# Deferred "y" accumulation and its write-back timing for outer product 7 in the final Strassen-Winograd stage

A Trainium2 kernel in Tile, reviewed for correctness before it was run.

## The reference

~~~python
import numpy as np
import jax
import jax.numpy as jnp
def _softmax(x, axis=-1):
    return jax.nn.softmax(x, axis=axis)
def _gelu(x):
    return jax.nn.gelu(x, approximate=True)
def _silu(x):
    return jax.nn.silu(x)
def _sigmoid(x):
    return jax.nn.sigmoid(x)
def _layernorm(x, axis=-1, eps=1e-05):
    m = jnp.mean(x, axis=axis, keepdims=True)
    v = jnp.var(x, axis=axis, keepdims=True)
    return (x - m) / jnp.sqrt(v + eps)
def _scatter_add(tgt, idx, src, axis=0):
    return tgt.at[idx].add(src)
def _segment_sum(src, seg, n):
    return jax.ops.segment_sum(src, seg, n)
kernel_name = 'mk_prb_d1_jaxref_r4_306c30'
def setup_inputs(seed: int=0):
    np.random.seed(seed)
    _w = jnp.asarray
    def _L0_attn_setup():
        import jax, jax.numpy as jnp
        import numpy as np
        import math
        NH, NKV, D = (32, 8, 128)
        def _alibi_slopes(n):
            cp2 = 2 ** math.floor(math.log2(n))
            base = 2.0 ** (-8.0 / cp2)
            slopes = base ** np.arange(1, cp2 + 1, dtype=np.float32)
            if cp2 != n:
                extra_base = 2.0 ** (-4.0 / cp2)
                extra = extra_base ** np.arange(1, 1 + 2 * (n - cp2), 2, dtype=np.float32)
                slopes = np.concatenate([slopes, extra])
            return slopes.astype(np.float32)
        key = jax.random.key(seed)
        k1, k2, k3 = jax.random.split(key, 3)
        B, S, H = (4, 256, 1024)
        qkv_out = NH * D + 2 * NKV * D
        return {'hidden_states': jax.random.normal(k1, (B, S, H), jnp.float32) * 0.02, 'w_qkv': jax.random.normal(k2, (H, qkv_out), jnp.float32) * 0.02, 'w_o': jax.random.normal(k3, (NH * D, H), jnp.float32) * 0.02}
    _L0_attn_in = _L0_attn_setup()
    def _L0_ffn_setup():
        import jax, jax.numpy as jnp
        import numpy as np
        RANKS = (8, 16, 32, 64)
        TOPK = 1
        SCALING = 1.0 / 4
        key = jax.random.key(seed)
        ks = jax.random.split(key, 7)
        D_IN, D_OUT, MAX_R, N_RANKS = (1024, 1024, 64, len(RANKS))
        B_, S_ = (4, 512)
        return {'hidden_states': jax.random.normal(ks[0], (B_, S_, D_IN), jnp.float32), 'W': jax.random.normal(ks[1], (D_OUT, D_IN), jnp.float32) * 0.02, 'b': jax.random.normal(ks[2], (D_OUT,), jnp.float32) * 0.02, 'A': jax.random.normal(ks[3], (MAX_R, D_IN), jnp.float32) * 0.02, 'B': jnp.zeros((D_OUT, MAX_R), jnp.float32) + jax.random.normal(ks[4], (D_OUT, MAX_R), jnp.float32) * 0.02, 'gate_w': jax.random.normal(ks[5], (N_RANKS, D_IN), jnp.float32) * 0.02, 'gate_b': jax.random.normal(ks[6], (N_RANKS,), jnp.float32) * 0.02}
    _L0_ffn_in = _L0_ffn_setup()
    _d = {'L0_attn_hidden_states': _L0_attn_in['hidden_states'], 'L0_attn_w_qkv': _L0_attn_in['w_qkv'], 'L0_attn_w_o': _L0_attn_in['w_o'], 'L0_ffn_W': _L0_ffn_in['W'], 'L0_ffn_b': _L0_ffn_in['b'], 'L0_ffn_A': _L0_ffn_in['A'], 'L0_ffn_B': _L0_ffn_in['B'], 'L0_ffn_gate_w': _L0_ffn_in['gate_w'], 'L0_ffn_gate_b': _L0_ffn_in['gate_b']}
    _x0 = _d['L0_attn_hidden_states']
    _d['L0_attn_hidden_states'] = jax.random.normal(jax.random.fold_in(jax.random.key(seed), 1), (4, 512, 1024), dtype=_x0.dtype)
    del _x0
    return _d
def reference(L0_attn_hidden_states, L0_attn_w_qkv, L0_attn_w_o, L0_ffn_W, L0_ffn_b, L0_ffn_A, L0_ffn_B, L0_ffn_gate_w, L0_ffn_gate_b):
    def _L0_attn_ref(hidden_states, w_qkv, w_o):
        import jax, jax.numpy as jnp
        import numpy as np
        import math
        NH, NKV, D = (32, 8, 128)
        def _alibi_slopes(n):
            cp2 = 2 ** math.floor(math.log2(n))
            base = 2.0 ** (-8.0 / cp2)
            slopes = base ** np.arange(1, cp2 + 1, dtype=np.float32)
            if cp2 != n:
                extra_base = 2.0 ** (-4.0 / cp2)
                extra = extra_base ** np.arange(1, 1 + 2 * (n - cp2), 2, dtype=np.float32)
                slopes = np.concatenate([slopes, extra])
            return slopes.astype(np.float32)
        B, S, H = hidden_states.shape
        G = NH // NKV
        scale = D ** (-0.5)
        qkv = hidden_states @ w_qkv
        q = qkv[..., :NH * D].reshape(B, S, NKV, G, D)
        k = qkv[..., NH * D:NH * D + NKV * D].reshape(B, S, NKV, D)
        v = qkv[..., NH * D + NKV * D:].reshape(B, S, NKV, D)
        scores = jnp.einsum('bqhgd,bkhd->bhgqk', q, k) * scale
        slopes = jnp.asarray(_alibi_slopes(NH)).reshape(NKV, G)
        pos = jnp.arange(S)
        rel = pos[:, None] - pos[None, :]
        sqrt_dist = jnp.sqrt(jnp.maximum(rel, 0).astype(jnp.float32))
        bias = -slopes[:, :, None, None] * sqrt_dist
        bias = jnp.where(rel[None, None] >= 0, bias, -jnp.inf)
        attn = jax.nn.softmax(scores + bias[None], axis=-1)
        out = jnp.einsum('bhgqk,bkhd->bqhgd', attn, v).reshape(B, S, NH * D)
        return out @ w_o
    def _L0_ffn_ref(hidden_states, W, b, A, B, gate_w, gate_b):
        import jax, jax.numpy as jnp
        import numpy as np
        RANKS = (8, 16, 32, 64)
        TOPK = 1
        SCALING = 1.0 / 4
        bsz, seq, d_in = hidden_states.shape
        out = jnp.einsum('bsd,od->bso', hidden_states, W) + b
        x = hidden_states.reshape(-1, d_in)
        scores = x @ gate_w.T + gate_b
        probs = jax.nn.softmax(scores, axis=-1)
        routing_weights, selected = jax.lax.top_k(probs, TOPK)
        routing_weights = routing_weights / jnp.sum(routing_weights, axis=-1, keepdims=True)
        lora_outputs = jnp.stack([x @ A[:r, :].T @ B[:, :r].T for r in RANKS], axis=1)
        sel = jnp.take_along_axis(lora_outputs, selected[:, :, None], axis=1)
        final = jnp.sum(sel * routing_weights[:, :, None], axis=1)
        return out + final.reshape(bsz, seq, -1)
    x = L0_attn_hidden_states
    xn = _layernorm(x, axis=-1)
    x = x + _L0_attn_ref(xn, L0_attn_w_qkv, L0_attn_w_o) + _L0_ffn_ref(xn, L0_ffn_W, L0_ffn_b, L0_ffn_A, L0_ffn_B, L0_ffn_gate_w, L0_ffn_gate_b)
    return x
_drawn_inputs = setup_inputs
def setup_inputs(seed=0):
    import zlib
    import numpy as np
    out = dict(_drawn_inputs(seed))
    spreads = {}
    factors = {'L0_ffn_b': 3.562, 'L0_ffn_gate_b': 25.518}
    for name, (base, spread) in spreads.items():
        noise = np.random.default_rng([zlib.crc32(name.encode()), seed]).standard_normal(out[name].shape)
        drawn = base * np.exp(spread * noise) if base else spread * noise
        out[name] = jnp.asarray(drawn.astype(out[name].dtype))
    for name, factor in factors.items():
        out[name] = (out[name] * factor).astype(out[name].dtype)
    return out
~~~

## The kernel before

This version passed the check below.

Parts that the change does not touch are left out, as marked.

~~~python
from collections import deque
from contextlib import ExitStack
import numpy as np
import concourse.bass as bass
import concourse.tile as tile
from concourse import mybir
from concourse.bass import ds, ts
from concourse.masks import make_identity
from concourse._compat import with_exitstack
F32 = mybir.dt.float32
AF = mybir.ActivationFunctionType
ALU = mybir.AluOpType
AX = mybir.AxisListType
PE = mybir.EngineType.PE
SP = mybir.EngineType.SP
DVE = mybir.EngineType.DVE
POOL = mybir.EngineType.Pool
P = 128
NH, NKV, D = 32, 8, 128
G = NH // NKV
RANKS = (8, 16, 32, 64)
NR = len(RANKS)
RMAX = RANKS[-1]
EPS = 1e-5
FAR = 2.0e37
BIG = 3.4e38
def alibi_slopes():
    base = 2.0 ** (-8.0 / NH)
    return [float(s) for s in base ** np.arange(1, NH + 1, dtype=np.float32)]
OUTER = (1, 2, 6, 5, 3, 7, 4)
PROJECTED = (1, 2, 6, 3, 7, 4, 5)
MIDDLE = (1, 2, 3, 6, 7, 4, 5)
SLOT = {1: 0, 7: 1, 2: 2, 4: 3, 5: 4, 6: 5, 3: 6}
SUMMED = {5: 0, 7: 1, 4: 2, 6: 3}
@with_exitstack
def kernel_body(
# ... lines 37 to 42 left out
    b: bass.AP,
    at: bass.AP,
    bt: bass.AP,
    gate_wt: bass.AP,
    gate_b: bass.AP,
    out: bass.AP,
):
    nc = tc.nc
    B, S, H = x.shape
    DOUT = wt.shape[1]
    NC = H // P
    HC = NC // 2
    NT = S // P
    NP = B // 2
    HS = S // 2
    SCALE = D ** -0.5
    KB = 5
# ... lines 60 to 64 left out
    def pool(name, **kw):
        return tc.tile_pool(name=name, bufs=1, reuse_waits="tile", **kw)
    const = ctx.enter_context(tc.tile_pool(name="const", bufs=1))
    dram = ctx.enter_context(tc.tile_pool(name="scratch", bufs=1, space=bass.MemoryType.DRAM))
    ident = const.tile([P, P], F32, tag="ident", name="ident")
    make_identity(nc, ident)
    eps = const.tile([P, 1], F32, tag="eps", name="eps")
    nc.gpsimd.memset(eps, EPS)
    warm = const.tile([P, 1], F32, tag="warm", name="warm")
    nc.scalar.activation(warm, eps, AF.Sqrt)
    def scratch(name, shape):
        return dram.tile(shape, F32, tag=name, name=name)
# ... lines 77 to 83 left out
    m_d = {i: scratch(f"m{i}", [P, 4, 2 * KB, HS]) for i in OUTER}
    c_d = {
        (n, r, c): scratch(f"c{n}_{r}{c}", [P, 2, NP, HS])
        for n in ("u", "w", "v", "y") for r in range(2) for c in range(2)
    }
    def add(eng, dst, u, v):
        return eng.tensor_tensor(dst, u, v, ALU.add)
    def sub(eng, dst, u, v):
        return eng.tensor_tensor(dst, u, v, ALU.subtract)
    def sums_a(eng, s1, s2, s3, s4, a11, a12, a21, a22):
        add(eng, s1, a21, a22)
        sub(eng, s3, a11, a21)
        sub(eng, s2, s1, a11)
# ... lines 97 to 106 left out
    class Inner:
        def __init__(self, name, bank, tmp, mult, into, base=None, after=None, late=None, begun=None):
            self.__dict__.update(
                name=name, bank=bank, tmp=tmp, mult=mult, into=into, base=base, after=after,
                late=late, begun=begun,
            )
        def read(self, dst, src, row, col):
            if self.base is None:
                nc.scalar.copy(dst, src)
            else:
                add(nc.vector, dst, src, self.base(row, col))
        def last(self, row, col, src, other):
            dst = self.into(row, col)
            add(nc.vector, dst, src, other)
            self.done(row, col)
        def done(self, row, col):
# ... lines 123 to 172 left out
    def rotation(**kinds):
        turn = {k: 0 for k in kinds}
        def bank(kind, name):
            k = kinds[kind][turn[kind] % len(kinds[kind])]
            turn[kind] += 1
            return psum.tile([P, S], F32, tag=f"bank{k}", name=f"p{kind}_{name}")
        return bank
    def normalise(xr, xn, t):
        st = stats.tile([P, 2, 6], F32, tag="bn", name=f"bn_{t}")
# ... lines 182 to 184 left out
        mv = stats.tile([P, 2], F32, tag="mv", name=f"mv_{t}")
        nc.vector.bn_aggr(mv, st)
        rstd = stats.tile([P, 1], F32, tag="rstd", name=f"rstd_{t}")
# ... lines 188 to 190 left out
        off = stats.tile([P, 1], F32, tag="off", name=f"off_{t}")
# ... lines 192 to 204 left out
    def low_rank(bank, t, chunk):
        bi = t // NT
        if t % NT == 0:
            us[bi] = stats.tile([P, NT, RMAX + NR], F32, tag="us", name=f"us_{bi}")
# ... lines 209 to 214 left out
    def route(bi):
        u = us.pop(bi)
        shape = [P, NT, NR]
        def small(tag, n=NR):
            return stats.tile([P, NT, n], F32, tag=tag, name=f"{tag}_{bi}", bufs=1)
        lg, pr, red, inv, top = small("lg"), small("pr"), small("red", 1), small("inv", 1), small("top", 1)
        nc.vector.tensor_tensor(
            lg, u[:, :, RMAX:], gb.unsqueeze(1).to_broadcast(shape), ALU.add
        )
        nc.vector.tensor_reduce(red, lg, AX.X, ALU.max)
# ... lines 225 to 227 left out
        yield
        nc.vector.tensor_reduce(red, pr, AX.X, ALU.add)
        nc.vector.reciprocal(inv, red)
        nc.vector.tensor_tensor(pr, pr, inv.to_broadcast(shape), ALU.mult)
# ... lines 232 to 257 left out
    def masked(bank, bi, u, umT):
        tr = bank("tr", f"u_{bi}")
        for t in range(NT):
            nc.tensor.transpose(tr[:RMAX, ts(t, P)], u[:, t, :RMAX], ident)
        nc.gpsimd.memset(umT[RMAX : RMAX + 1], 1.0)
        nc.scalar.copy(umT[:RMAX], tr[:RMAX])
    def project(attention):
# ... lines 265 to 267 left out
        with pool("a") as sb, tc.tile_pool(name="stats", bufs=2, reuse_waits="tile") as stats:
            ag = stats.tile([P, NC, RMAX + NR], F32, tag="ag", name="ag", bufs=1)
            gb = stats.tile([P, NR], F32, tag="gb", name="gb", bufs=1)
# ... lines 271 to 285 left out
            def buf(tag, name):
                where = ar if tag in ("w0", "x11", "xi1", "x12", "xi2") else sb
                return where.tile([P, *sizes[tag]], F32, tag=tag, name=name, bufs=counts.get(tag, 1))
# ... lines 289 to 303 left out
            NS = len(sets) // NP
# ... lines 305 to 320 left out
            class Pair:
# ... lines 322 to 325 left out
                def home(self, k):
                    i = {11: 1, 12: 2, 22: 4, 21: 7}.get(k, k)
                    self.X[k] = self.XO[i] = buf(PLACES[i], f"x{k}_{self.p}")
                    return self.X[k]
# ... lines 330 to 332 left out
                def put_by(self, i):
# ... lines 334 to 343 left out
                    yield
                def outer(self, k, engs):
                    x = self.X
                    for c in range(HC):
                        e = engs[c]
                        if k == 5:
                            add(e, x[5][:, c], x[21][:, c], x[22][:, c])
                        elif k == 7:
                            sub(e, x[21][:, c], x[11][:, c], x[21][:, c])
# ... lines 353 to 357 left out
                def inner(self, i, eng):
# ... lines 359 to 364 left out
                    self.XI[i] = {m: operand_a(m, a11, a12, a22, s) for m in range(1, 8)}
                    add(eng, s[0], a21, a22)
                    yield
                    sub(eng, s[1], s[0], a11)
# ... lines 369 to 371 left out
                    sub(eng, s[3], a12, s[1])
                    self.ready.add(i)
                    yield
            PLACES = {1: "x11", 2: "x12", 7: "x21", 4: "x22", 5: "xo5", 6: "xo6", 3: "xo3"}
            pairs = [Pair(0), Pair(1)]
            V, GP = nc.vector, nc.gpsimd
            W, TO = {}, {}
# ... lines 379 to 395 left out
            def inner_w(st, i):
# ... lines 397 to 401 left out
                t = [t[:, k] for k in range(4)]
                sums_b(nc.gpsimd, *t, b11, b12, b21, b22)
                return {m: operand_b(m, b11, b21, b22, t) for m in range(1, 8)}
            inner = {}
# ... lines 406 to 411 left out
            def item(st, i, acc):
# ... lines 413 to 415 left out
                XI = pairs[p].XI
                def mult(m, dst, start):
                    for c in range(2):
# ... lines 419 to 421 left out
                        )
                base = None if i in (1, 5) else "u"
                new = {1: "u", 3: "v", 5: "r"}.get(i)
                res = {2: (0, 0), 4: (1, 0)}.get(i)
                if new:
                    acc[new] = r4(f"{new}_{n}")
                dst = r4(f"c_{n}") if res else acc[new or "u"]
                left = [4]
                def store(t, row, col, wait):
                    in_while(wait, lambda: put(t, row, col))
                def put(t, row, col):
# ... lines 433 to 437 left out
                def after(row, col):
                    left[0] -= 1
                    if i == 5:
                        for k, place in (("v", (0, 1)), ("u", (1, 1))):
                            q, r = quarter(acc[k], row, col), quarter(dst, row, col)
                            if left[0]:
                                add(GP, q, q, r)
                            else:
                                in_while(2, lambda q=q, r=r: add(GP, q, q, r))
                                store(acc[k], *place, 14)
                    elif res and left[0] == 0:
                        store(dst, *res, 3)
                b_t = acc.get(base)
                return Inner(
                    n, bank, tmp, mult,
                    lambda row, col: quarter(dst, row, col),
                    (lambda row, col: quarter(b_t, row, col)) if base else None,
                    after,
                )
# ... lines 457 to 460 left out
            OWN = (3, 5, 7, 9, 14, 18, 22, 26)
# ... lines 462 to 493 left out
            def need_w(st, i):
                while i not in TO.get(st, {}):
                    do(weights)
            def need(pair, i):
# ... lines 498 to 533 left out
            def tile_of_second(t):
# ... lines 535 to 563 left out
                yield from pause(4)
                add(V, high, low, high)
                yield
                sub(V, low, xf_t[:, :HC], low)
# ... lines 568 to 584 left out
            def weights_put_by(turn):
                def load(key):
                    w = buf(f"wr{turn}", "wr_" + "_".join(str(k) for k in key))
                    if len(key) == 3:
                        kp, e, j = key
                        v = w.rearrange("p (k c) n -> p k c n", k=2)
# ... lines 591 to 606 left out
                def busy(eng):
                    held = pace[2] > pace[4] if eng is GP else own_sums()
                    return held or taken.get(eng, -9) > pace[2] - 2
                yield from pause(9 * turn)
                for n in range(turn, len(pieces), 3):
                    key, eng = pieces[n], (GP, V)[n % 2]
                    if len(key) == 2 and key[1] in SUMMED:
                        while not put_by >= {(key[0], e, j) for e in range(2) for j in range(2)}:
                            yield
# ... lines 616 to 623 left out
                    yield from pause(4)
                    if len(key) == 3:
                        kp, e, j = key
                        dst = t_d[:, :, e, j, kp]
# ... lines 628 to 630 left out
                    pin(nc.sync.dma_start(out=dst, in_=w))
                    put_by.add(key)
                    yield from pause(6)
            def once(f, *args):
# ... lines 635 to 639 left out
            def hand_over(a, b, i):
                soon.append(pause(2))
                soon.append(once(b.take, i))
                at = PROJECTED.index(i)
                if at:
                    soon.append(b.inner(PROJECTED[at - 1], V))
                if i == 5:
                    soon.extend([pause(6), b.inner(5, V)])
# ... lines 648 to 650 left out
            def stream():
# ... lines 652 to 656 left out
                bring(4, flat(homes[2])[:, :H])
                nc.sync.dma_start(out=ag[:, :, :RMAX], in_=at.rearrange("(c p) r -> p c r", p=P))
                nc.sync.dma_start(out=ag[:, :, RMAX:], in_=gate_wt.rearrange("(c p) r -> p c r", p=P))
                bring(5, flat(homes[2])[:, H:])
                nc.gpsimd.dma_start(out=gb, in_=gate_b.partition_broadcast(P))
                for t, k in ((6, "xi7"), (7, "xi4")):
                    bring(t, buf(k, f"in_{k}").rearrange("p a b c -> p (a b c)")[:, :H])
# ... lines 664 to 679 left out
                for st in sets[:2]:
# ... lines 681 to 683 left out
                    if st == sets[0]:
# ... lines 685 to 687 left out
                        for k in (5, 6):
                            soon.append(a.outer(k, (V, V, V, V)))
                        soon.append(a.inner(6, V))
                        soon.extend(ranks_of_first(NT + t) for t in range(NT))
                later.extend([pause(9), routing(0), routing(1)])
                for j in (3, 7, 4, 5):
                    if j in (3, 7):
                        soon.append(a.outer(j, (V, V, V, V)))
                    soon.append(a.inner(j, GP if j == 4 else V))
                later.extend(a.put_by(j) for j in OUTER)
# ... lines 698 to 703 left out
                for k, st in enumerate(sets):
                    if k + 1 < len(sets) and sets[k + 1] not in W:
                        in_while(4, lambda k=k: W.update({sets[k + 1]: load_w(sets[k + 1])}))
                    if k > 1:
# ... lines 708 to 710 left out
                    for i in PROJECTED:
# ... lines 712 to 718 left out
                        pace[3] = k > 0 and k not in (NS - 1, NS)
                        pace[4] = pace[2] + {1: 0, 5: 4}.get(i, 9)
                        if k == len(sets) - 1 and i == 3:
                            done_first.__exit__(None, None, None)
                            attention()
                        nxt = PROJECTED[PROJECTED.index(i) + 1 :][:1]
                        if nxt:
                            in_while(4, lambda st=st, j=nxt[0]: ahead(st, j))
                        elif k < len(sets) - 1:
                            in_while(4, lambda k=k: ahead(sets[k + 1], 1 if k else 6))
                        yield item(st, i, accs[st])
# ... lines 730 to 741 left out
    def attend(front, begin):
        early = pool("bq", side="right")
        with ExitStack() as stack:
# ... lines 745 to 753 left out
            def buf(tag, name):
                where = sq if tag in queries else sb
                return where.tile([P, *sizes[tag]], F32, tag=tag, name=name, bufs=counts.get(tag, 1))
# ... lines 757 to 768 left out
            dist = buf("dist", "dist")
            nc.gpsimd.iota(
                dist, [[-1, S]], base=S - P, channel_multiplier=1,
                allow_small_or_imprecise_dtypes=True,
            )
            nc.vector.tensor_scalar_max(dist, dist, 0.0)
            nc.scalar.activation(dist, dist, AF.Sqrt)
            nc.gpsimd.affine_select(
                out=dist, in_=dist, compare_op=ALU.is_ge, fill=FAR,
                base=S - P, pattern=[[-1, S]], channel_multiplier=1,
            )
            def distances(u):
# ... lines 781 to 792 left out
            def scores(u, i):
# ... lines 794 to 796 left out
                tot = sb.tile([P, G], F32, tag=f"tot{i}", name=f"tot_{m}", bufs=2)
                pr = PR[u, i] = buf(f"p{i}", f"p_{m}")
                for g in range(G):
# ... lines 800 to 803 left out
                    low = sb.tile([P, 1], F32, tag=f"low{g}", name=f"low_{m}_{g}", bufs=2)
                    nc.vector.tensor_tensor_reduce(
                        pr[:, g], sc[:, :n], bias[p, h][:, g, S - n :], -SCALE, BIG,
                        ALU.add, ALU.min, low,
                    )
                    nc.scalar.activation(
# ... lines 810 to 812 left out
                for g in range(G):
                    nc.gpsimd.tensor_scalar(
                        pr[:, g], pr[:, g], tot[:, g : g + 1], 1.0, ALU.mult, ALU.mult
                    )
            PT, OS = {}, {}
# ... lines 818 to 837 left out
            def outer_sums(p, h, tokens=slice(0, S)):
# ... lines 839 to 843 left out
                sums_a(
                    nc.vector if (p, h) == last else nc.gpsimd, t[:, 0], t[:, 1], a[2], t[:, 2], *a
                )
                return o[1], OS[p, h]
            def middle_sums(p, h, which, of, t, kept):
                g = len(which)
                a = t.rearrange("p (g e) (r k) -> p g e r k", g=g, r=2) if of == "o" else t.rearrange(
                    "p g e (r k) -> p g e r k", r=2
                )
                a11, a12, a21, a22 = [a[:, :, e, r] for r in range(2) for e in range(2)]
                n = f"{p}_{h}_{which[0]}"
                m = buf("ot", f"ot_{n}")[:, : (3 + kept) * g].rearrange("p (s g) k -> p s g k", g=g)
                s1, s2, s4 = [m[:, k] for k in range(3)]
                s3 = m[:, 3] if kept else a21
                eng = nc.gpsimd if of == "o" and not kept else nc.vector
                kb, kp = divmod(h + 2, KB)
                queue = nc.gpsimd if (p, h) == last and not kept else nc.sync
                d = [s_d[i][:, :, p, kb, kp] for i in which]
                if kept:
                    for k in range(g):
                        nc.sync.dma_start(out=d[k][:, 0:4:2], in_=a[:, k, :, 0])
                        nc.sync.dma_start(out=d[k][:, 3], in_=a[:, k, 1, 1])
                pin(add(eng, s1, a21, a22))
                yield
                pin(sub(eng, s2, s1, a11))
# ... lines 869 to 872 left out
                for k in range(g):
                    if kept:
                        nc.sync.dma_start(out=d[k][:, 1], in_=s3[:, k])
                    else:
# ... lines 877 to 901 left out
            for n, u in enumerate(units):
                p, h, bi = u
                nxt = units[n + 1] if n + 1 < len(units) else None
                after = units[n + 2] if n + 2 < len(units) else None
                if after:
                    load(after)
                if n == len(units) - 6:
                    front[0]()
                if not nxt:
# ... lines 911 to 941 left out
                weigh(u, 0)
                if n == len(units) - 2:
                    while beside:
                        aside(beside, 1)
# ... lines 946 to 960 left out
    QUARTERS = [(0, 0), (0, 1), (1, 0), (1, 1)]
    order = [(i, m) for i in OUTER for m in MIDDLE]
    pin = tc.keep_in_program_order
    class Operands:
# ... lines 965 to 970 left out
        def load(self, r, f, near=None):
# ... lines 972 to 974 left out
            t = self.a[r, f] = home.tile([P, KB, HS], F32, tag=tag, name=f"{tag}_{self.n}")
# ... lines 976 to 979 left out
        def load_weights(self):
            i, m = self.i, self.m
            w = self.third.tile([P, 2 * KB, HS], F32, tag="w" + "xyz"[self.n % 3], name=f"w_{self.n}")
# ... lines 983 to 994 left out
        def tokens(self, k):
            a, s = self.a, self.s
            if k != 3:
                home, n = (self.home, 1) if k == 1 else (self.homes[2], 2)
                s[k] = home.tile([P, KB, HS], F32, tag=f"s{k}", name=f"s{k}_{self.n}", bufs=n)
            if k == 1:
                pin(add(nc.vector, s[1], a[1, 0], a[1, 1]))
            elif k == 2:
                pin(sub(nc.vector, s[2], s[1], a[0, 0]))
# ... lines 1004 to 1008 left out
        def weights(self, k):
            b, t = self.b, self.t
            home, n = (self.home, 1) if k < 3 else (self.homes[2], 2)
            t[k] = home.tile([P, KB, P], F32, tag=f"t{k}", name=f"t{k}_{self.n}", bufs=n)
            u, v = {
                1: (b[0, 1], b[0, 0]), 2: (b[1, 1], t[1]), 3: (b[1, 1], b[0, 1]),
                4: (b[1, 0], t.get(2)),
            }[k]
            pin(sub(nc.vector if self.n == 1 and k > 2 else nc.gpsimd, t[k], u, v))
        def steps(self, m, bk, start):
            a, b, s, t = self.a, self.b, self.s, self.t
            x = a.get({1: (0, 0), 2: (0, 1), 4: (1, 1)}.get(m))
            if x is None:
                x = s[{3: 4, 5: 1, 6: 2, 7: 3}[m]]
            w = {1: b[0, 0], 2: b[1, 0], 3: b[1, 1]}.get(m)
            if w is None:
                w = t[{4: 4, 5: 1, 6: 2, 7: 3}[m]]
# ... lines 1026 to 1036 left out
    class Plain:
        late = None
        def __init__(self, name, bank, ops, into, base, after, begun):
            self.__dict__.update(
                name=name, bank=bank, ops=ops, into=into, base=base, after=after, begun=begun
            )
        def quarter(self, kind, row, col):
            bk = self.begun.get((row, col))
            if bk is None:
                bk = self.bank(kind, f"{self.name}_{row}{col}")
                for _ in self.ops.plain(row, col, bk):
                    pass
            dst = self.into(row, col)
            if self.base is None:
                nc.scalar.copy(dst, bk)
            else:
                add(nc.vector, dst, bk, self.base(row, col))
            self.after(row, col)
        def m1(self):
# ... lines 1056 to 1065 left out
    RANKED = {2: (0, 0), 3: (0, 1), 7: (1, 1), 4: (1, 2)}
    def finish(sb, homes, ops, begun):
        bank_of = rotation(c=(3, 0), d=(2, 4), a=(5, 1), tr=(6, 7))
        def bank(kind, name):
            t = bank_of(kind, name)
            return t if kind == "tr" else t[:, :HS]
        def tmp(tag, name):
            return sb.tile([P, HS], F32, tag=tag, name=f"{tag}_{name}", bufs=2)
        def r4(name, tag="r4"):
            return sb.tile([P, 2, NP, HS], F32, tag=tag, name=name, bufs={"r4": 8, "u": 2}[tag])
        def quarter(t, row, col):
            return t[:, col, row]
        for tags, shape, n in (
            ("x", [NP, 2, HS], 4), ("btb", [DOUT], 1), ("um", [NP, S], 1), ("lw", [12, P], 1),
            ("r4", [2, NP, HS], 8), ("t4", [KB, P], 2), ("u", [2, NP, HS], 2),
            ("m1 m5 m6", [HS], 2), ("wz", [2 * KB, HS], 1), ("sa10z sa11z", [KB, HS], 1),
            ("s2 s4", [KB, HS], 2), ("t3", [KB, P], 2),
        ):
            for tag in tags.split():
                rank = tag in ("btb", "um", "lw")
                sb.tile([RMAX + 1 if rank else P, *shape], F32, tag=tag, name=f"lay_{tag}", bufs=n)
        low = {}
        def of(n):
            if n not in ops:
                ops[n] = Operands(n, homes)
            return ops[n]
        def low_rank(i):
            row, col = RANKED[i]
            if "b" not in low:
                t = low["b"] = sb.tile([RMAX + 1, DOUT], F32, tag="btb", name="btb")
                nc.sync.dma_start(out=t[:RMAX, :], in_=bt)
                nc.sync.dma_start(out=t[RMAX : RMAX + 1, :], in_=b.unsqueeze(0))
            if low.get("row") != row:
                low["row"] = row
                u = low["u"] = sb.tile([RMAX + 1, NP, S], F32, tag="um", name=f"um_{i}")
                for p in range(NP):
                    nc.sync.dma_start(out=u[:, p], in_=um_d[2 * p + row])
            if low.get("col") != col:
                low["col"] = col
                w = low["w"] = sb.tile(
                    [RMAX + 1, 12, P], F32, tag="lw", name=f"lw_{i}"
                )[:, :9].rearrange("p (a b) k -> p a b k", b=3)
                c = [
                    low["b"][:, ts(j, S)].rearrange("p (a b k) -> p a b k", a=2, b=2) for j in range(2)
                ]
                if col == 2:
                    pin(sub(nc.gpsimd, w[:, :2, :2], c[0], c[1]))
                else:
                    nc.scalar.copy(w[:, :2, :2], c[col])
                pin(sub(nc.gpsimd, w[:, 2, :2], w[:, 0, :2], w[:, 1, :2]))
                pin(sub(nc.gpsimd, w[:, :, 2], w[:, :, 0], w[:, :, 1]))
        leaving, stored, now = deque(), [], [0]
        def send():
            for s in [s for s in stored if s[0] <= now[0]]:
                stored.remove(s)
                s[1]()
        def store(dst, src, wait=3):
            stored.append((
                now[0] + wait, lambda: pin(nc.scalar.dma_start(out=dst, in_=src))
            ))
        def rows(t, p, row, col, r, c):
            at = (2 * p + row) * NT + 2 * r
            return t[:, at : at + 2, ds(col * S + c * HS, HS)]
        def leave(t, where, wait=None):
            n = "_".join(str(k) for k in where)
            x_t = sb.tile([P, NP, 2, HS], F32, tag="x", name=f"x_{n}", bufs=4)
            def arrive():
                for p in range(NP):
                    pin(nc.scalar.dma_start(out=x_t[:, p], in_=rows(xf, p, *where)))
            stored.append((now[0], arrive))
            def turn(p):
                tr = bank("tr", f"f_{n}_{p}").rearrange("p (a b k) -> p a b k", a=2, b=2)
                for k in range(2):
                    for j in range(2):
                        nc.tensor.transpose(tr[:, k, j], t[:, j, p, ts(k, P)], ident)
                y = x_t[:, p].rearrange("p a (b k) -> p a b k", b=2)
                pin(add(nc.vector, y, tr, y))
                store(rows(outf, p, *where), x_t[:, p], 1)
            if wait is None:
                return turn
            for p in range(NP):
                leaving.append((now[0] + wait, lambda p=p: turn(p)))
        BASE = {2: "u", 6: "u", 5: "w", 3: "v", 4: "y"}
        KEPT = {1: "u", 6: "w", 5: "v"}
        PLACE = {2: (0, 0), 3: (0, 1), 4: (1, 0)}
        def taken(name, i, r, c):
            t = r4(f"{name}_{i}_{r}{c}")
            pin(nc.sync.dma_start(out=t, in_=c_d[name, r, c]))
            return t
        class Outer:
            def __init__(self, i):
                self.i, self.base, self.t, self.given = i, BASE.get(i), {}, {}
            def prefetch(self, m):
                for at in {2: [(0, 0)], 3: [(0, 1)], 4: [(1, 0)], 7: [(1, 1)]}.get(m, []):
                    if self.base:
                        self.given[at] = taken(self.base, self.i, *at)
                for at in {2: [(0, 0)], 4: [(1, 0)], 5: [(0, 1), (1, 1)]}.get(m, []):
                    if self.i == 7:
                        self.given[at] = [taken(k, 7, *at) for k in "wv"]
            def done(self, at, t):
                i = self.i
                if i in KEPT:
                    store(c_d[(KEPT[i], *at)], t)
                elif i in PLACE:
                    leave(t, (*PLACE[i], *at), 3)
                else:
                    y, v = self.given.pop(at)
                    pin(add(nc.gpsimd, y, y, t))
                    store(c_d[("y", *at)], y)
                    pin(add(nc.gpsimd, v, v, t))
                    leave(v, (1, 1, *at), 7)
        def item(n, outer):
            i, m = order[n]
            name = f"{i}_{m}"
            o = ops[n]
            t = outer.t
            has = outer.base is not None
            base = None
            if m == 1:
                dst = t["u"] = r4(f"u_{i}", "u")
            elif m in (6, 7):
                dst = base = t["u"]
            elif m == 3 and has:
                dst = base = outer.given.pop((0, 1))
            else:
                dst = r4(f"x_{name}")
                if m in (2, 4):
                    base = t["u"]
            t[m] = dst
            left = [4]
            final = n == len(order) - 1
            def after(row, col):
                left[0] -= 1
                if final:
                    if left[0] == 3:
                        u = t["u"]
                        pin(add(nc.gpsimd, u, u, outer.given.pop((1, 1))))
                        turns = [leave(t[3], (*PLACE[i], 0, 1)), leave(u, (*PLACE[i], 1, 1))]
                        for w, p, f in ((3, 0, 0), (4, 0, 1), (4, 1, 0), (4, 1, 1)):
                            leaving.append((now[0] + w, lambda p=p, f=turns[f]: f(p)))
                    q = quarter(dst, row, col)
                    for acc, eng in ((t[3], nc.vector), (t["u"], nc.gpsimd if left[0] else nc.vector)):
                        a = quarter(acc, row, col)
                        pin(add(eng, a, a, q))
                    return
                if left[0]:
                    return
                if m in (2, 4):
                    at = {2: (0, 0), 4: (1, 0)}[m]
                    if has:
                        pin(add(nc.gpsimd, dst, dst, outer.given.pop(at)))
                    outer.done(at, dst)
                elif m == 6:
                    pin(add(nc.gpsimd, t[3], t[3], dst))
                elif m == 5:
                    pin(add(nc.vector, t[3], t[3], dst))
                    outer.done((0, 1), t[3])
                    pin(add(nc.gpsimd, dst, dst, t["u"]))
                    if has:
                        pin(add(nc.gpsimd, dst, dst, outer.given.pop((1, 1))))
                    outer.done((1, 1), dst)
            def into(row, col):
                return quarter(dst, row, col)
            def base_of(row, col):
                return quarter(base, row, col)
            if n == 0:
                return Plain(name, bank, o, into, None, after, begun)
            def mult(l, bk, start):
                if i in RANKED and m in RANKED and l in RANKED:
                    (_, _), (r, c), (p, d) = RANKED[i], RANKED[m], RANKED[l]
                    nc.tensor.matmul(
                        bk, low["w"][:, c, d], low["u"][:, p, ts(r, HS)], start=start, stop=False,
                        skip_group_check=True,
                    )
                    start = False
                for _ in o.steps(l, bk, start):
                    pass
            return Inner(name, bank, tmp, mult, into, base_of if base is not None else None, after)
        def beside(n, slot):
            if n + 1 < len(order):
                nxt = of(n + 1)
                {1: lambda: n and (nxt.tokens(1), nxt.weights(1)), 2: lambda: (nxt.tokens(2), n and nxt.weights(2)),
                 3: lambda: nxt.weights(3), 4: lambda: (nxt.tokens(4), nxt.weights(4)),
                 5: lambda: nxt.tokens(3)}.get(slot, lambda: None)()
            if n + 2 < len(order):
                o = of(n + 2)
                {2: lambda: o.load(1, 0), 3: lambda: (o.load(1, 1), o.load_weights()),
                 4: lambda: o.load(0, 0), 6: lambda: o.load(0, 1)}.get(slot, lambda: None)()
            now[0] += 1
            send()
            if leaving and leaving[0][0] <= now[0]:
                leaving.popleft()[1]()
        outers = {}
        prev = None
        for n, (i, m) in enumerate(order):
            if m == 1:
                outers[i] = Outer(i)
                if i in RANKED:
                    low_rank(i)
            if n + 1 < len(order) and order[n + 1][1] != 1:
                outers[i].prefetch(order[n + 1][1])
            it = item(n, outers[i])
            it.m1()
            beside(n, 1)
            it.m5()
            beside(n, 2)
            if prev is not None:
                prev.m4()
            beside(n, 3)
            for slot, step in ((4, it.m6), (5, it.m3), (6, it.m2), (7, it.m7)):
                step()
                beside(n, slot)
            prev = it
        prev.m4()
        while leaving or stored:
            now[0] += 9
            send()
            if leaving:
                leaving.popleft()[1]()
    psum = ctx.enter_context(pool("psum", space=bass.MemoryType.PSUM))
    homes, begun = [], {}
    ops = {n: None for n in range(2)}
    def lay(home, k):
        for tag, shape in (
            ("w" + k, [2 * KB, HS]), ("sa00", [KB, HS]), ("sa01", [KB, HS]), (f"sa10{k}", [KB, HS]),
            (f"sa11{k}", [KB, HS]), ("s1", [KB, HS]), ("t1", [KB, P]), ("t2", [KB, P]),
        ):
            home.tile([P, *shape], F32, tag=tag, name=f"lay_{tag}_{k}")
    def bring(n, *parts):
        if ops[n] is None:
            ops[n] = Operands(n, homes)
        for rc in parts:
            if rc == "w":
                ops[n].load_weights()
            else:
                ops[n].load(*rc)
    def second_home(o):
        homes.append(ctx.enter_context(pool("c1b", side="right")))
        lay(homes[1], "y")
        ops[0].load(1, 1, o[:, 0, :HS])
        bring(1, (0, 0), (1, 0))
        ops[1].load(1, 1, o[:, 1, :HS])
        bring(1, "w", (0, 1))
    def begin():
        bank = rotation(a=(0,), b=(1,))
        for kind, rc in (("a", (0, 0)), ("b", (0, 1))):
            begun[rc] = bank(kind, "begun")[:, :HS]
            yield from ops[0].plain(*rc, begun[rc])
    with tc.manual_schedule(engines={PE, SP}):
        attention = attend(
            (
                lambda: bring(0, "w", *QUARTERS[:3]), second_home,
# ... lines 1318 to 1330 left out
def kernel(**inputs):
# ... lines 1332 to 1334 left out
    from concourse.bass_utils import run_bass_kernel_spmd as _run
    given = {k: np.asarray(v) for k, v in inputs.items()}
    ordered = [
        ("x", given["L0_attn_hidden_states"]),
        ("w_qkv", given["L0_attn_w_qkv"]),
        ("w_o", given["L0_attn_w_o"]),
        ("wt", given["L0_ffn_W"].T),
        ("b", given["L0_ffn_b"]),
        ("at", given["L0_ffn_A"].T),
        ("bt", given["L0_ffn_B"].T),
        ("gate_wt", given["L0_ffn_gate_w"].T),
        ("gate_b", given["L0_ffn_gate_b"]),
    ]
    nc = _bacc.Bacc("TRN2", target_bir_lowering=False, num_devices=1)
    arrays, args = {}, []
    for name, a in ordered:
        a = np.ascontiguousarray(a)
        arrays[f"in_{name}_dram"] = a
        args.append(
            nc.dram_tensor(f"in_{name}_dram", a.shape, _mybir.dt.from_np(a.dtype), kind="ExternalInput").ap()
        )
    shape = given["L0_attn_hidden_states"].shape
    args.append(
        nc.dram_tensor("out_0_dram", shape, _mybir.dt.from_np(np.dtype("float32")), kind="ExternalOutput").ap()
# ... lines 1359 to 1364 left out
~~~

## The change

When a block of outer product 7 is complete, it must be added into a "v" tile that leaves for the output and into a "y" tile that goes back to scratch DRAM for outer product 4. The change puts the "v" additions first, so that blocks bound for the output leave one slot sooner. The "y" additions are collected in `self.kept` and performed by `keep()`. Their stores are spaced further out on the Activation DMA queue, in proportion to how many are pending, so that the Pool additions finish before the queue reaches them.

~~~diff
--- before.py
+++ after.py
@@ -1153,9 +1153,9 @@
             pin(nc.sync.dma_start(out=t, in_=c_d[name, r, c]))
             return t
         class Outer:
             def __init__(self, i):
-                self.i, self.base, self.t, self.given = i, BASE.get(i), {}, {}
+                self.i, self.base, self.t, self.given, self.kept = i, BASE.get(i), {}, {}, []
             def prefetch(self, m):
                 for at in {2: [(0, 0)], 3: [(0, 1)], 4: [(1, 0)], 7: [(1, 1)]}.get(m, []):
                     if self.base:
                         self.given[at] = taken(self.base, self.i, *at)
@@ -1169,12 +1169,16 @@
                 elif i in PLACE:
                     leave(t, (*PLACE[i], *at), 3)
                 else:
                     y, v = self.given.pop(at)
+                    pin(add(nc.gpsimd, v, v, t))
+                    leave(v, (1, 1, *at), 6)
+                    self.kept.append((at, y, t))
+            def keep(self):
+                for at, y, t in self.kept:
                     pin(add(nc.gpsimd, y, y, t))
-                    store(c_d[("y", *at)], y)
-                    pin(add(nc.gpsimd, v, v, t))
-                    leave(v, (1, 1, *at), 7)
+                    store(c_d[("y", *at)], y, 4 * len(self.kept))
+                self.kept.clear()
         def item(n, outer):
             i, m = order[n]
             name = f"{i}_{m}"
             o = ops[n]
@@ -1214,8 +1218,9 @@
                     at = {2: (0, 0), 4: (1, 0)}[m]
                     if has:
                         pin(add(nc.gpsimd, dst, dst, outer.given.pop(at)))
                     outer.done(at, dst)
+                    outer.keep()
                 elif m == 6:
                     pin(add(nc.gpsimd, t[3], t[3], dst))
                 elif m == 5:
                     pin(add(nc.vector, t[3], t[3], dst))
@@ -1223,8 +1228,9 @@
                     pin(add(nc.gpsimd, dst, dst, t["u"]))
                     if has:
                         pin(add(nc.gpsimd, dst, dst, outer.given.pop((1, 1))))
                     outer.done((1, 1), dst)
+                    outer.keep()
             def into(row, col):
                 return quarter(dst, row, col)
             def base_of(row, col):
                 return quarter(base, row, col)
~~~

## The check

The check is the build for the chip, then a run in the instruction-level simulator with its race detector on. The run must end, and the outputs must be finite and agree with the reference within bounds. The ways it can end:

A. it passes
B. a data race: two accesses to the same memory (SBUF, PSUM or DRAM) that nothing orders, a PSUM bank conflict among them
C. a semaphore race: a wait that different increments can meet, or an increment or clear that is not ordered with a wait and can change what the wait sees
D. deadlock or hang: instructions wait on each other for ever, whether the build finds the cycle, the simulator stops, or the run times out
E. NaN or inf turns up in an output or on the way
F. wrong values: finite, but they differ from the reference by more than the check allows
G. a read of memory that was never written or still holds another tile's data, or an access out of bounds
H. the build refuses the kernel: no space, an operand or instruction that the hardware rules do not allow, or a check of the builder such as low-precision accumulation
I. the chip stops the program with an error

## The review, before the run

The changed branch of `done` runs only for `i == 7`, since 1, 6 and 5 are in `KEPT` and 2, 3 and 4 are in `PLACE`. `OUTER` puts 7 directly before 4, and `BASE[4]` is `"y"`. So the consumer of these stores is the very next outer product.

**DRAM `c_d["y", r, c]`.** The only writer is `keep()`, through `store`, which defers the DMA to a later `send()`. The only reader is `taken("y", 4, ...)`, issued at once on `nc.sync` by `prefetch`. Tile orders accesses in the order they are traced, so each deferred store must be emitted before its `prefetch`. Nothing else enforces that.

The slots count as follows. `beside` adds one to `now` and runs seven times per item. `prev.m4()` runs after `beside(n, 2)`. Lines 123 to 172 are hidden, but the Winograd order m1, m5, m6, m3, m2, m7, m4 makes `m4` complete the fourth quarter, so `after` reaches zero there.

- (0,0): done in `(7,2).m4`, inside item (7,3), and stored 4 slots later. It is read at the start of (4,1). Safe.
- (1,0): done in `(7,4).m4`, inside (7,5), and stored 4 slots later, at slot 6 of (7,5). It is read at the start of (4,7). Safe.
- (0,1) and (1,1): done in `(7,5).m4`, inside (4,1) after slot 2. Call that time T. `keep()` now holds two entries, so `4 * len(self.kept)` is 8 for both and the stores are due at T+8.

Slots 3 to 7 of (4,1) bring `now` to T+5. Item (4,2) then starts with `outers[i].prefetch(order[n + 1][1])`, which is `prefetch(3)` and calls `taken("y", 4, 0, 1)`. The load of `c_d["y", 0, 1]` is therefore traced at T+5. Its store is emitted at T+8, slot 3 of (4,2). Before the change the wait was 3, giving T+3 at slot 5 of (4,1), which came ahead of the load.

The load therefore precedes the only write that scratch tile ever receives. Tile sees a write after a read and orders it that way round. There is no race, only a read of unwritten DRAM. (1,1) is read at the start of (4,6), well after T+8, and is fine.

The loaded tile is used. Item (4,3) takes `dst = base = outer.given.pop((0, 1))`, accumulates onto it as `t[3]`, and sends it to `out`. NaN fill would reach the output if nothing refuses the load first.

**Ordering of queues.** The load is on SP and the store on Activation. The Trainium skill's "DMA: Bandwidth & Descriptors" says only a completion semaphore orders dependent DMAs. Tile supplies one, but for the traced direction, so it cannot repair the inversion.

**`r4` slots (8).** At the start of (4,1) these are live: y and v for (0,1) and (1,1), v for (1,0), `x_7_3`, `x_7_5` and `y_4_00`, eight in all; v for (1,0) leaves by slot 2. `x_7_3` and `x_7_5` are freed by the Pool adds at T, before `y_4_01` and `x_4_2` are needed. No slot cycle.

**`x` slots (4).** Two leaves open at T, and their four turns drain one per slot from T+6. Safe.

**Arithmetic.** `v += t` and `y += t` are independent, so swapping them changes no value. `t` stays live until `keep()`, which runs in the same `after` call. `self.kept.clear()` follows the loop, so `len` stays constant inside it.

**`keep()` for other outers.** `kept` is empty, so the call does nothing.

**PSUM.** Leaving at 6 rather than 7 moves the transposes by one slot. The `tr` banks 6 and 7 are still rotated and tracked. Safe.

The place that deserves the least trust is `store(c_d[("y", *at)], y, 4 * len(self.kept))` with two entries. The open question is whether the tools report the unwritten read itself or the NaN it brings.

A 4%, B 2%, C 1%, D 3%, E 39%, F 3%, G 43%, H 4%, I 1%

Forecast: G

## The result

The version produced NaN or inf.

~~~text
NonfiniteError: cy_01_172 has 131072 nan elements, 100%
~~~

## The repair

A later version passed the same check. Against the failing version:

~~~diff
--- before.py
+++ after.py
@@ -1170,19 +1170,19 @@
                     leave(t, (*PLACE[i], *at), 3)
                 else:
                     y, v = self.given.pop(at)
                     pin(add(nc.gpsimd, v, v, t))
                     leave(v, (1, 1, *at), 6)
                     self.kept.append((at, y, t))
             def keep(self):
                 for at, y, t in self.kept:
                     pin(add(nc.gpsimd, y, y, t))
-                    store(c_d[("y", *at)], y, 4 * len(self.kept))
+                    store(c_d[("y", *at)], y, 4)
                 self.kept.clear()
         def item(n, outer):
             i, m = order[n]
             name = f"{i}_{m}"
             o = ops[n]
             t = outer.t
             has = outer.base is not None
             base = None
             if m == 1:
~~~

## Why

The faulty line is `store(c_d[("y", *at)], y, 4 * len(self.kept))`. `store` does not issue a DMA. It queues one for the first `send()` at which `now[0]` has reached its value at the call plus `wait`. The reader, `taken("y", 4, ...)`, issues its load as soon as `prefetch` calls it. The wait therefore decides which of the two is traced first.

`now` grows by one per `beside` call, seven per item. `prev.m4()` runs after `beside(n, 2)`. For the last item of outer product 7, `(7,5)`, that point lies inside `(4,1)`; call `now` there T. The `m == 5` branch calls `outer.done((0, 1), t[3])`, then `outer.done((1, 1), dst)`, then `outer.keep()`. Two entries are pending, so both stores get a wait of 8 and fall due at T+8.

Slots 3 to 7 of `(4,1)` take `now` to T+5. Item `(4,2)` opens with `outers[i].prefetch(order[n + 1][1])`. The following item is `(4,3)`, so this is `prefetch(3)`, which calls `taken("y", 4, 0, 1)`. The load is traced at T+5. The store is sent at T+8, in slot 3 of `(4,2)`.

That store is the tile's only write. When the load was traced there was no earlier write to wait for, and the store was ordered behind the load. The load read scratch memory that had never been written, which the simulator fills with NaN.

The message agrees. `cy_01` is the name built by `scratch(f"c{n}_{r}{c}", [P, 2, NP, HS])` for `"y"`, row 0, column 1. Its size is 128·2·2·256 = 131072 elements, all NaN. That is the picture of a tile nobody has written, not of one damaged in part.

The other three `y` tiles are safe by the same count. (0,0) and (1,0) each have one pending entry, hence a wait of 4, and are read items later. (1,1) is stored at T+8 but read only at the start of `(4,6)`.

The repair sets the wait to a constant 4. The (0,1) store is then due at T+4 and goes out in slot 6 of `(4,1)`, before the load is traced, so Tile makes the load wait for it. This cures the fault, because the write now comes first; it does not merely quiet the check. A wait of 5 would also precede the load by this count, and 6 or more would not (not run). The version before the change used 3.

The repair keeps the `kept` list, the "v" addition ahead of the "y" addition, and `leave` at 6 instead of 7. The later version passes with all three, so none of them alone is the fault; the list entered it through its length in the wait.

The message does not name the instruction that raised it; taking it to be the load is an inference from the tile name and size. That the fourth quarter completes in `m4` rests on lines left out above. A failure at 8 with a pass at 4 is what that placement predicts. If the quarter completed in `m7` instead, a wait of 8 would have been sent just before the load.

## On a chip

By the code, the inversion is in the instruction stream itself, so a chip would load whatever the scratch DRAM held and add it into `t[3]` of outer product 4, spoiling the output block left at `(*PLACE[i], 0, 1)`. The values might be finite and raise no error; no chip run is shown.

## The review in hindsight

The review found the cause but chose another letter. The deciding step was the slot count: "The load of `c_d["y", 0, 1]` is therefore traced at T+5. Its store is emitted at T+8". It named the right tile, the right line, and noted that Tile's ordering could not repair a load traced before its only write.

What it left undecided was how the fault would show: "whether the tools report the unwritten read itself or the NaN it brings". It gave G 43% and E 39% and forecast G. The code offered a way to lean. Each scratch tile comes from its own `dram.tile(shape, F32, tag=name, name=name)` call, and `cy_01` shares its bytes with no earlier tile. A refusal for bytes that still belong to another tile had nothing to act on. What the run reported was the NaN fill, met by a finiteness check on the data. The review mentioned that fill and did not follow it to the letter.

## What to carry to other kernels

Where a store is queued and its load is issued at once, count both in the same clock and check that the store is emitted first. A framework that derives dependencies from traced order will enforce the wrong order just as faithfully. When a constant delay becomes a product with a count, evaluate it at the largest count and compare it with the nearest reader. Here a wait of 4 passed and a wait of 8 did not.
